# A change to a kernel

A Trainium2 kernel in Tile. Each change is traced through the code before it is run; then its result is given, and at the end why.

## The inputs

The reference program's inputs, by name, type and shape:

~~~text
x: float32 [128, 64, 128]
cond_1024: float32 [128, 128]
ctx_1024: float32 [128, 64, 128]
L0_xcond_adaln_w: float32 [128, 768]
L0_xcond_adaln_b: float32 [768]
L0_xcond_qkv_w: float32 [128, 384]
L0_xcond_qkv_b: float32 [384]
L0_xcond_sa_proj_w: float32 [128, 128]
L0_xcond_sa_proj_b: float32 [128]
L0_xcond_q_w: float32 [128, 128]
L0_xcond_q_b: float32 [128]
L0_xcond_kv_w: float32 [128, 256]
L0_xcond_kv_b: float32 [256]
L0_xcond_ca_proj_w: float32 [128, 128]
L0_xcond_ca_proj_b: float32 [128]
L0_xcond_fc1_w: float32 [128, 512]
L0_xcond_fc1_b: float32 [512]
L0_xcond_fc2_w: float32 [512, 128]
L0_xcond_fc2_b: float32 [128]
L1_xcond_Wq: float32 [128, 128]
L1_xcond_bq: float32 [128]
L1_xcond_Wkv: float32 [128, 256]
L1_xcond_bkv: float32 [256]
L1_xcond_Wp: float32 [128, 128]
L1_xcond_bp: float32 [128]
L1_xcond_Wss_q: float32 [128, 256]
L1_xcond_bss_q: float32 [256]
L1_xcond_Wss_kv: float32 [128, 256]
L1_xcond_bss_kv: float32 [256]
L2_xcond_W_mod: float32 [128, 768]
L2_xcond_b_mod: float32 [768]
L2_xcond_W_qkv: float32 [128, 384]
L2_xcond_b_qkv: float32 [384]
L2_xcond_W_proj: float32 [128, 128]
L2_xcond_b_proj: float32 [128]
L2_xcond_W_qc: float32 [128, 128]
L2_xcond_b_qc: float32 [128]
L2_xcond_W_kvc: float32 [128, 256]
L2_xcond_b_kvc: float32 [256]
L2_xcond_W_cproj: float32 [128, 128]
L2_xcond_b_cproj: float32 [128]
L2_xcond_W_mlp1: float32 [128, 512]
L2_xcond_b_mlp1: float32 [512]
L2_xcond_W_mlp2: float32 [512, 128]
L2_xcond_b_mlp2: float32 [128]
L3_xcond_ln_gamma: float32 [128]
L3_xcond_ln_beta: float32 [128]
L3_xcond_Wq: float32 [128, 128]
L3_xcond_Wk: float32 [128, 128]
L3_xcond_Wv: float32 [128, 128]
L3_xcond_router_W: float32 [384, 3]
L3_xcond_router_b: float32 [3]
L3_xcond_e_w1: float32 [3, 384, 256]
L3_xcond_e_b1: float32 [3, 256]
L3_xcond_e_w2: float32 [3, 256, 128]
L3_xcond_e_b2: float32 [3, 128]
L3_xcond_gate_w1: float32 [384, 128]
L3_xcond_gate_b1: float32 [128]
L3_xcond_gate_w2: float32 [128, 128]
L3_xcond_gate_b2: float32 [128]
L3_xcond_out_w: float32 [128, 128]
L3_xcond_out_b: float32 [128]
~~~

## The kernel

This version passes the check below.

~~~python
from contextlib import ExitStack
import concourse.bass as bass
import concourse.tile as tile
from concourse import mybir
from concourse.bass import ts
from concourse.masks import make_identity
from concourse._compat import with_exitstack
F32 = mybir.dt.float32
AF = mybir.ActivationFunctionType
ALU = mybir.AluOpType
AX = mybir.AxisListType
PSUM = bass.MemoryType.PSUM
P = 128
NST = 16
TT = 4
NB = 8
L = 64
NT = TT * P
HD = 8
_VECS = [
    ("L0_xcond_adaln_b", 6), ("L0_xcond_qkv_b", 3), ("L0_xcond_sa_proj_b", 1),
    ("L0_xcond_q_b", 1), ("L0_xcond_kv_b", 2), ("L0_xcond_fc1_b", 4), ("L0_xcond_fc2_b", 1),
    ("L1_xcond_bq", 1), ("L1_xcond_bkv", 2), ("L1_xcond_bss_q", 2), ("L1_xcond_bss_kv", 2),
    ("L2_xcond_b_mod", 6), ("L2_xcond_b_qkv", 3), ("L2_xcond_b_proj", 1),
    ("L2_xcond_b_qc", 1), ("L2_xcond_b_kvc", 2), ("L2_xcond_b_mlp1", 4), ("L2_xcond_b_mlp2", 1),
    ("L3_xcond_ln_gamma", 1), ("L3_xcond_ln_beta", 1), ("L3_xcond_e_b1", 6),
    ("L3_xcond_gate_b1", 1), ("L3_xcond_gate_b2", 1), ("L3_xcond_out_b", 1),
]
_NVEC = sum(n for _, n in _VECS)
_ROW = {}
for _name, _n in _VECS:
    _ROW[_name] = sum(n for _, n in _VECS[: len(_ROW)])
_WTS = {
    "L0_xcond_adaln_w": (1, 768), "L0_xcond_qkv_w": (1, 384), "L0_xcond_sa_proj_w": (1, 128),
    "L0_xcond_q_w": (1, 128), "L0_xcond_kv_w": (1, 256), "L0_xcond_ca_proj_w": (1, 128),
    "L0_xcond_fc1_w": (1, 512), "L0_xcond_fc2_w": (4, 128),
    "L1_xcond_Wss_q": (1, 256), "L1_xcond_Wss_kv": (1, 256), "L1_xcond_Wq": (1, 128),
    "L1_xcond_Wkv": (1, 256), "L1_xcond_Wp": (1, 128),
    "L2_xcond_W_mod": (1, 768), "L2_xcond_W_qkv": (1, 384), "L2_xcond_W_proj": (1, 128),
    "L2_xcond_W_qc": (1, 128), "L2_xcond_W_kvc": (1, 256), "L2_xcond_W_cproj": (1, 128),
    "L2_xcond_W_mlp1": (1, 512), "L2_xcond_W_mlp2": (4, 128),
    "L3_xcond_Wq": (1, 128), "L3_xcond_Wk": (1, 128), "L3_xcond_Wv": (1, 128),
    "L3_xcond_router_W": (3, 3), "L3_xcond_e_w1": (9, 256), "L3_xcond_e_w2": (6, 128),
    "L3_xcond_gate_w1": (3, 128), "L3_xcond_gate_w2": (1, 128), "L3_xcond_out_w": (1, 128),
}
_RAW = [
    "x", "cond_1024", "ctx_1024", *_WTS,
    "L0_xcond_ca_proj_b", "L1_xcond_bp", "L2_xcond_b_cproj", "L3_xcond_router_b", "L3_xcond_e_b2",
]
@with_exitstack
def tile_kernel(ctx: ExitStack, tc: tile.TileContext, a: dict, out: bass.AP):
    nc = tc.nc
    V, S, G, T = nc.vector, nc.scalar, nc.gpsimd, nc.tensor
    cp = ctx.enter_context(tc.tile_pool(name="cp", bufs=1))
    def const(shape, name):
        return cp.tile(shape, F32, tag=name, name=name)
    x_d = a["x"].rearrange("b n c -> (b n) c").rearrange("(s t p) c -> s p t c", t=TT, p=P)
    ctx_d = a["ctx_1024"].rearrange("b n c -> (b n) c").rearrange("(s t p) c -> s p t c", t=TT, p=P)
    out_d = out.rearrange("b n c -> (b n) c").rearrange("(s t p) c -> s p t c", t=TT, p=P)
    cond = const([P, P], "cond")
    nc.sync.dma_start(cond, a["cond_1024"])
    vec_rows = const([_NVEC, P], "vec_rows")
    nc.scalar.dma_start(vec_rows, a["vecs"])
    mask = const([P, 4], "mask")
    nc.scalar.dma_start(mask, a["mask"])
    w = {}
    def load_weights(prefix, pool=cp):
        for name, (k, n) in _WTS.items():
            if name.startswith(prefix):
                t = pool.tile([P, k, n], F32, tag=name, name=name)
                src = a[name]
                if len(src.shape) == 3:
                    src = src.rearrange("e c n -> (e c) n")
                nc.sync.dma_start(t, src.rearrange("(k p) n -> p k n", p=P))
                w[name] = t
    xs = [const([P, TT, P], f"x{s}") for s in range(NST)]
    def load_groups(which):
        for s in which:
            nc.sync.dma_start(xs[s], x_d[s])
    load_weights("L0_xcond_adaln")
    load_groups((0, 1))
    load_weights(("L0_xcond_qkv", "L0_xcond_sa"))
    load_groups((2, 3))
    load_weights(("L0_xcond_q_", "L0_xcond_kv", "L0_xcond_ca", "L0_xcond_f"))
    load_groups(range(4, NST))
    load_weights("L1")
    load_weights("L2")
    load_weights(("L3_xcond_W", "L3_xcond_r", "L3_xcond_g", "L3_xcond_o"))
    row_bias = {}
    for name, n in (("L0_xcond_ca_proj_b", P), ("L1_xcond_bp", P), ("L2_xcond_b_cproj", P), ("L3_xcond_router_b", 3)):
        t = const([P, n], name)
        nc.scalar.dma_start(t, a[name].rearrange("(o n) -> o n", o=1).broadcast_to([P, n]))
        row_bias[name] = t
    e_b2 = const([3, P], "e_b2")
    nc.scalar.dma_start(e_b2, a["L3_xcond_e_b2"])
    ident = const([P, P], "ident")
    make_identity(nc, ident)
    nhalf = const([P, TT], "nhalf")
    G.memset(nhalf, -0.5)
    stack = ExitStack()
    mp = stack.enter_context(tc.tile_pool(name="mp", bufs=1))
    dp = ctx.enter_context(tc.tile_pool(name="dp", bufs=1, space=bass.MemoryType.DRAM))
    pools = (
        stack.enter_context(tc.tile_pool(name="wk", bufs=2)),
        stack.enter_context(tc.tile_pool(name="mm", bufs=2, space=PSUM)),
        stack.enter_context(tc.tile_pool(name="sc", bufs=1, space=PSUM)),
        stack.enter_context(tc.tile_pool(name="pt", bufs=1, space=PSUM)),
    )
    def mm(name):
        return pools[1].tile([P, 512], F32, tag="mm", name=name)
    vbds = [mp.tile([P, NB, 8, 32], F32, tag=f"vbd{i}", name=f"vbd{i}") for i in range(2)]
    def clear(t):
        G.memset(t, 0.0)
        G.memset(t[0:L, :, :, 16:17], 1.0)
        G.memset(t[L:P, :, :, 17:18], 1.0)
    vec = const([P, _NVEC], "vec")
    vec1 = const([P, _NVEC], "vec1")
    condT = const([P, P], "condT")
    scT = const([P, P], "scT")
    mods = {}
    def col(name, i=0):
        r = _ROW[name] + i
        return vec[:, r : r + 1]
    proj_bias = {}
    def modulations(wname, bname, n, scales):
        mods[wname] = const([P, n, P], "mod_" + wname)
        def part(which):
            pm = mm("pm")
            for j, i in enumerate(which):
                T.matmul(pm[:, ts(j, P)], w[wname][:, 0, ts(i, P)], scT, start=True, stop=True)
            for j, i in enumerate(which):
                r = _ROW[bname] + i
                b = (vec1 if i in scales else vec)[:, r : r + 1]
                V.tensor_scalar_add(mods[wname][:, i, :], pm[:, ts(j, P)], b)
        return [lambda q=q: part(range(q, min(q + 2, n))) for q in range(0, n, 2)]
    def folded_column(wp, bp, bv, i):
        pb = mm("pb")
        T.matmul(pb[:, 0:1], w[wp][:, 0], col(bv, i), start=True, stop=True)
        t = const([P, 1], "pb_" + wp)
        V.tensor_add(t, pb[:, 0:1], col(bp))
        proj_bias[wp] = t
    gates = {}
    def gate_table(wmod, wp):
        table = dp.tile([2, P, P], F32, tag="gate_" + wp, name="gate_" + wp)
        rows = const([P, 2, P], "gate_rows")
        gb = const([P, P], "gate_bias")
        V.tensor_scalar_mul(gb, mods[wmod][:, 2, :], proj_bias[wp])
        pg = mm("pg")
        for i, src in enumerate((mods[wmod][:, 2, :], gb)):
            T.transpose(pg[:, ts(i, P)], src, ident)
        V.tensor_copy(rows, pg[:, 0 : 2 * P].rearrange("p (i c) -> p i c", i=2))
        nc.sync.dma_start(table.rearrange("i b c -> b i c"), rows)
        gates[wp] = table
    def folded_row(wp, bp, bv):
        bvs = const([P, P], "bvs")
        V.tensor_copy(bvs, col(bv, 1).broadcast_to([P, P]))
        pb = mm("pb")
        T.matmul(pb[:, :P], bvs, w[wp][:, 0], start=True, stop=True)
        V.tensor_add(row_bias[bp], row_bias[bp], pb[:, :P])
        proj_bias[wp] = row_bias[bp]
    def condition():
        pc = mm("pc")
        T.transpose(pc[:, :P], cond, ident)
        V.tensor_copy(condT, pc[:, :P])
        S.activation(scT, pc[:, :P], AF.Silu)
        pv = mm("pv")
        T.transpose(pv[:, :_NVEC], vec_rows, ident[:_NVEC, :_NVEC])
        V.tensor_copy(vec, pv[:, :_NVEC])
        V.tensor_scalar_add(vec1, vec, 1.0)
    first_mods = modulations("L0_xcond_adaln_w", "L0_xcond_adaln_b", 6, (1, 4))
    def first_tables():
        folded_column("L0_xcond_sa_proj_w", "L0_xcond_sa_proj_b", "L0_xcond_qkv_b", 2)
        gate_table("L0_xcond_adaln_w", "L0_xcond_sa_proj_w")
        folded_row("L0_xcond_ca_proj_w", "L0_xcond_ca_proj_b", "L0_xcond_kv_b")
    later_tables = [
        *modulations("L1_xcond_Wss_kv", "L1_xcond_bss_kv", 2, (0,)),
        *modulations("L1_xcond_Wss_q", "L1_xcond_bss_q", 2, (0,)),
        *modulations("L2_xcond_W_mod", "L2_xcond_b_mod", 6, (1, 4)),
        lambda: folded_row("L1_xcond_Wp", "L1_xcond_bp", "L1_xcond_bkv"),
        lambda: folded_column("L2_xcond_W_proj", "L2_xcond_b_proj", "L2_xcond_b_qkv", 2),
        lambda: gate_table("L2_xcond_W_mod", "L2_xcond_W_proj"),
        lambda: folded_row("L2_xcond_W_cproj", "L2_xcond_b_cproj", "L2_xcond_b_kvc"),
    ]
    def mod(name, i, s):
        return mods[name][:, i, ts(s, NB)].unsqueeze(2).broadcast_to([P, NB, L])
    def by_batch(t):
        return t.rearrange("p (b l) -> p b l", b=NB)
    ctx_rs = {eps: const([P, NST, TT], f"ctx_rs{i}") for i, eps in enumerate((1e-5, 1e-6))}
    ctx_nb = {eps: const([P, NST, TT], f"ctx_nb{i}") for i, eps in enumerate((1e-5, 1e-6))}
    def stats(pool, src, mv):
        st = pool.tile([P, TT, 6], F32, tag="st", name="st")
        for t in range(TT):
            V.bn_stats(st[:, t, :], src[:, t, :])
        for t in range(TT):
            V.bn_aggr(mv[:, t, :], st[:, t, :])
    def inv_std(pool, mv, eps, tag="rs"):
        rs = pool.tile([P, TT], F32, tag=tag, name=tag)
        return power(rs, mv, eps)
    def power(rs, mv, eps):
        G.tensor_scalar(rs, mv[:, :, 1], eps, 1.0, ALU.add, ALU.mult)
        G.tensor_tensor(rs, rs, nhalf, ALU.pow)
        return rs
    def stats_of(pool, src, eps):
        mv = pool.tile([P, TT, 2], F32, tag="mv", name="mv")
        stats(pool, src, mv)
        return mv, inv_std(pool, mv, eps)
    def transposed(psum, src):
        ps = psum.tile([P, 512], F32, tag="mm", name="psT")
        for t in range(TT):
            T.transpose(ps[:, ts(t, P)], src[:, t, :], ident)
        return ps
    def modulated(pool, ps, name, scale, shift, s, tag="xm"):
        xm = pool.tile([P, NT], F32, tag=tag, name=tag)
        V.tensor_tensor(by_batch(xm), by_batch(ps), mod(name, scale, s), ALU.mult)
        G.tensor_tensor(by_batch(xm), by_batch(xm), mod(name, shift, s), ALU.add)
        return xm
    def modulated_by_act(pool, ps, name, scale, shift, s, tag="xm"):
        xm = pool.tile([P, NT], F32, tag=tag, name=tag)
        for b in range(NB):
            k = NB * s + b
            S.activation(
                xm[:, ts(b, L)], ps[:, ts(b, L)], AF.Identity,
                bias=mods[name][:, shift, k : k + 1], scale=mods[name][:, scale, k : k + 1],
            )
        return xm
    def normed_by_pool(pool, src, mv, rs, tag):
        nmu = pool.tile([P, TT], F32, tag="nmu" + tag, name="nmu")
        G.tensor_scalar(nmu, mv[:, :, 0], -1.0, 0.0, ALU.mult, ALU.add)
        xn = pool.tile([P, TT, P], F32, tag=tag, name=tag)
        for t in range(TT):
            G.tensor_scalar(
                xn[:, t, :], src[:, t, :], nmu[:, t : t + 1], rs[:, t : t + 1], ALU.add, ALU.mult
            )
        return xn
    def copied(pool, ps, tag):
        t = pool.tile([P, NT], F32, tag=tag, name=tag)
        S.copy(t, ps)
        return t
    turn = [0]
    def prepare(pools, at):
        pool, psum = pools[:2]
        s, layer = at["s"], at["layer"]
        eps = 1e-5 if layer == "L1c" else 1e-6
        cross = layer[2] == "c"
        if cross:
            c = pool.tile([P, TT, P], F32, tag="c", name="c", bufs=3)
            nc.sync.dma_start(c, ctx_d[s])
        yield
        mv, rs = stats_of(pool, xs[s], eps)
        yield
        xn = normed_by_pool(pool, xs[s], mv, rs, "xn")
        if cross:
            cn = c
            if layer != "L0c":
                cn = pool.tile([P, TT, P], F32, tag="cn", name="cn", bufs=1)
                for t in range(TT):
                    S.activation(
                        cn[:, t, :], c[:, t, :], AF.Identity,
                        bias=ctx_nb[eps][:, s, t : t + 1], scale=ctx_rs[eps][:, s, t : t + 1],
                    )
        yield
        if layer == "L1c":
            kv_in = modulated_by_act(pool, transposed(psum, cn), "L1_xcond_Wss_kv", 0, 1, s, "cm")
        elif cross:
            kv_in = copied(pool, transposed(psum, cn), "cm")
        else:
            q_in = kv_in = modulated_by_act(pool, transposed(psum, xn), at["wmod"], 1, 0, s)
        yield
        if not cross:
            pass
        elif layer == "L1c":
            q_in = modulated(pool, transposed(psum, xn), "L1_xcond_Wss_q", 0, 1, s)
        else:
            q_in = copied(pool, transposed(psum, xn), "xm")
        yield
        pk = psum.tile([P, 512], F32, tag="mm", name="pk")
        T.matmul(pk, at["wk"], kv_in, start=True, stop=True)
        kT = pool.tile([P, NT], F32, tag="kT", name="kT")
        S.activation(kT, pk, AF.Identity, bias=at["bk"])
        i = turn[0] % 2
        turn[0] += 1
        vbd = vbds[i]
        kbd = pool.tile([P, 4, NB, L], F32, tag="kbd", name="kbd")
        for j in range(4):
            G.tensor_scalar(
                kbd[:, j], by_batch(kT), mask[:, j : j + 1], 1.0, ALU.mult, ALU.mult
            )
        yield
        pq = psum.tile([P, 512], F32, tag="mm", name="pq")
        T.matmul(pq, at["wq"], q_in, start=True, stop=True)
        qT = pool.tile([P, NT], F32, tag="qT", name="qT")
        S.activation(qT, pq, AF.Identity, bias=at["bq"])
        yield
        wv_pair = at["wv"].rearrange("p (i j d) -> p j i d", j=2, d=HD)
        pvv = psum.tile([P, NB, L], F32, tag="mm", name="pvv")
        for b in range(NB):
            for j in range(2):
                T.matmul(
                    pvv[ts(j, L), b, :], kv_in[:, ts(b, L)], wv_pair[:, j],
                    start=True, stop=True,
                )
        pv4 = pvv.rearrange("p b (i d) -> p b i d", d=HD)
        S.copy(vbd[0:L, :, :, 0:HD], pv4[0:L])
        S.copy(vbd[L:P, :, :, HD : 2 * HD], pv4[L:P])
        at.update(qT=qT, kbd=kbd, vbd=vbd)
    def scores(pools, at, u):
        pool, _, psc, _ = pools
        qT, kbd = at["qT"], at["kbd"]
        sc = psc.tile([P, 4, 512], F32, tag="sc", name="sc")
        for t2 in range(2):
            for h in range(2):
                b = 4 * u + 2 * t2 + h
                for g in range(4):
                    T.matmul(
                        sc[ts(h, L), g, ts(t2, 256)],
                        qT[ts(g, 32), ts(b, L)],
                        kbd[ts(g, 32), :, b, :],
                        start=True, stop=True,
                    )
        mx = pool.tile([P, 32], F32, tag="mx", name="mx")
        V.tensor_reduce(mx, sc.rearrange("p g (m k) -> p (g m) k", k=L), AX.X, ALU.max)
        e = pool.tile([P, 32, L], F32, tag="e", name="e")
        V.tensor_tensor(
            e, sc.rearrange("p g (m k) -> p (g m) k", k=L),
            mx.unsqueeze(2).broadcast_to([P, 32, L]), ALU.subtract,
        )
        return e
    def turned(pools, e, eT, gg):
        pp = pools[3].tile([P, 2, 512], F32, tag="pt", name="pp")
        e6 = e.rearrange("p (g t i j) k -> p g t i (j k)", g=4, t=2, i=2)
        for g2 in range(2):
            for i in range(2):
                for t2 in range(2):
                    for h in range(2):
                        T.transpose(
                            pp[:, h, ts(4 * g2 + 2 * i + t2, L)],
                            e6[ts(h, L), 2 * gg + g2, t2, i], ident[ts(h, L), ts(h, L)],
                        )
        S.activation(eT[:, gg], pp, AF.Exp, scale=HD ** -0.5)
    def weighted(pools, at, u, eT):
        pool, psum = pools[:2]
        po = psum.tile([P, 2, 256], F32, tag="mm", name="po")
        e7 = eT.rearrange("p a h (g i t q) -> p a h g i t q", g=2, i=2, t=2)
        for i in range(2):
            for t2 in range(2):
                for h in range(2):
                    for g in range(4):
                        T.matmul(
                            po[ts(g, 32), i, ts(2 * t2 + h, L)],
                            at["vbd"][:, 4 * u + 2 * t2 + h, 2 * g + i, :],
                            e7[:, g // 2, h, g % 2, i, t2, :],
                            start=True, stop=True,
                        )
        if u == 0:
            at["o"] = pool.tile([P, 2, NT], F32, tag="o", name="o")
        S.copy(at["o"][:, :, ts(u, 256)], po)
    def finish(pools, at):
        pool, psum = pools[:2]
        s, o = at["s"], at["o"]
        cross = at["layer"][2] == "c"
        sums = dp.tile([16, NT], F32, tag="sums", name="sums", bufs=2)
        for g in range(4):
            nc.sync.dma_start(
                sums[ts(g, 4), :].rearrange("(i j) t -> j i t", i=2),
                o[32 * g + 16 : 32 * g + 18, :, :],
            )
        rc = pool.tile([P, L], F32, tag="rc", name="rc")
        nc.sync.dma_start(rc, sums.rearrange("h (c t) -> (h c) t", t=L))
        for g in range(4):
            nc.sync.dma_start(o[32 * g + 16 : 32 * g + 32, 0, :], o[32 * g : 32 * g + 16, 1, :])
        yield
        V.reciprocal(rc, rc)
        recs = dp.tile([16, NT], F32, tag="recs", name="recs", bufs=2)
        nc.sync.dma_start(recs.rearrange("h (c t) -> (h c) t", t=L), rc)
        rb = pool.tile([P, NT], F32, tag="rb", name="rb", bufs=1)
        nc.sync.dma_start(rb, recs.unsqueeze(1).broadcast_to([16, HD, NT]))
        if not cross:
            gt = []
            for i in range(2):
                t = pool.tile([P, TT, P], F32, tag=f"gt{i}", name="gt")
                for h in range(2):
                    r = gates[at["wp"]][i].rearrange("(s t h) c -> s h t c", t=TT, h=2)[s, h]
                    nc.sync.dma_start(t[ts(h, L)], r.unsqueeze(0).broadcast_to([L, TT, P]))
                gt.append(t)
        yield
        oT = pool.tile([P, NT], F32, tag="oT", name="oT", bufs=1)
        G.tensor_tensor(oT, o[:, 0, :], rb, ALU.mult)
        bias = proj_bias[at["wp"]].unsqueeze(1).broadcast_to([P, TT, P]) if cross else gt[1]
        G.tensor_tensor(xs[s], xs[s], bias, ALU.add)
        yield
        py = psum.tile([P, TT, P], F32, tag="mm", name="py")
        for t in range(TT):
            T.matmul(py[:, t, :], oT[:, ts(t, P)], w[at["wp"]][:, 0], start=True, stop=True)
        if cross:
            V.tensor_add(xs[s], xs[s], py)
        else:
            y = pool.tile([P, TT, P], F32, tag="y", name="y")
            V.tensor_tensor(y, py, gt[0], ALU.mult)
            G.tensor_tensor(xs[s], xs[s], y, ALU.add)
    def attend(pools, ats):
        n = len(ats)
        prep = [prepare(pools, at) for at in ats]
        fin = [finish(pools, at) for at in ats]
        def go(gens, i):
            if 0 <= i < n:
                next(gens[i], None)
        def ahead(*which):
            for i in which:
                go(prep, i)
        heads = [
            lambda: ahead(0, 1, 2, 0, 1, 0, 1),
            lambda: ahead(0, 0, 0, 0, 0),
            lambda: ahead(2, 1, 1, 2, 3, 3),
        ]
        halves = [dict(at=at, u=u) for at in ats for u in range(2)]
        def step(k):
            i, u = divmod(k, 2)
            now, last, past = (
                halves[k - d] if 0 <= k - d < 2 * n else None for d in range(3)
            )
            if u == 0:
                go(prep, i + 4)
            if now:
                now["e"] = scores(pools, now["at"], now["u"])
            if last:
                last["eT"] = pools[0].tile([P, 2, 2, 512], F32, tag="eT", name="eT")
                turned(pools, last["e"], last["eT"], 0)
            if past:
                weighted(pools, past["at"], past["u"], past["eT"])
            if u == 0:
                go(fin, i - 3)
                go(prep, i + 1)
            else:
                go(prep, i + 1)
            if last:
                turned(pools, last["e"], last["eT"], 1)
            if u == 0:
                go(prep, i + 2)
                go(fin, i - 2)
                go(prep, i + 3)
            else:
                go(prep, i + 1)
                go(prep, i + 2)
                go(fin, i - 1)
                go(fin, i - 2)
                go(prep, i + 4)
        return heads, [lambda k=k: step(k) for k in range(2 * n + 5)]
    def attention_of(s, layer):
        if layer[2] == "s":
            wmod, wqkv, bqkv, wp = {
                "L0s": ("L0_xcond_adaln_w", "L0_xcond_qkv_w", "L0_xcond_qkv_b", "L0_xcond_sa_proj_w"),
                "L2s": ("L2_xcond_W_mod", "L2_xcond_W_qkv", "L2_xcond_b_qkv", "L2_xcond_W_proj"),
            }[layer]
            m = w[wqkv][:, 0]
            return dict(
                s=s, layer=layer, wmod=wmod, wp=wp, wq=m[:, 0:P], bq=col(bqkv, 0),
                wk=m[:, P : 2 * P], bk=col(bqkv, 1), wv=m[:, 2 * P : 3 * P],
            )
        wq, bq, wkv, bkv, wp = {
            "L0c": (
                "L0_xcond_q_w", "L0_xcond_q_b", "L0_xcond_kv_w", "L0_xcond_kv_b",
                "L0_xcond_ca_proj_w",
            ),
            "L1c": ("L1_xcond_Wq", "L1_xcond_bq", "L1_xcond_Wkv", "L1_xcond_bkv", "L1_xcond_Wp"),
            "L2c": (
                "L2_xcond_W_qc", "L2_xcond_b_qc", "L2_xcond_W_kvc", "L2_xcond_b_kvc",
                "L2_xcond_W_cproj",
            ),
        }[layer]
        m = w[wkv][:, 0]
        return dict(
            s=s, layer=layer, wp=wp, wq=w[wq][:, 0], bq=col(bq), wk=m[:, 0:P], bk=col(bkv, 0),
            wv=m[:, P : 2 * P],
        )
    def measure_context(s):
        pool = pools[0]
        c = pool.tile([P, TT, P], F32, tag="c", name="c", bufs=3)
        nc.sync.dma_start(c, ctx_d[s])
        mv = pool.tile([P, TT, 2], F32, tag="mvc", name="mvc")
        stats(pool, c, mv)
        nmu = pool.tile([P, TT], F32, tag="nmuc", name="nmuc")
        G.tensor_scalar(nmu, mv[:, :, 0], -1.0, 0.0, ALU.mult, ALU.add)
        for eps in ctx_rs:
            rs = power(ctx_rs[eps][:, s], mv, eps)
            G.tensor_tensor(ctx_nb[eps][:, s], nmu, rs, ALU.mult)
    def mlp(wmod, w1, b1, w2, b2, beside):
        pool, psum, psc, ppt = pools
        def measure(d):
            d["mv"], d["rs"] = stats_of(pool, xs[d["s"]], 1e-6)
        def norm(d):
            d["xn"] = normed_by_pool(pool, xs[d["s"]], d["mv"], d["rs"], "xn")
        def enter(d):
            d["xm"] = modulated(pool, transposed(psum, d["xn"]), wmod, 4, 3, d["s"])
            d["h"] = pool.tile([P, 4, NT], F32, tag="e", name="h")
        def hidden(d, f):
            if f == 0:
                d["ph"] = psc.tile([P, 4, 512], F32, tag="sc", name="ph")
            ph = d["ph"][:, f]
            T.matmul(ph, w[w1][:, 0, ts(f, P)], d["xm"], start=True, stop=True)
            S.activation(d["h"][:, f, :], ph, AF.Gelu_apprx_tanh, bias=col(b1, f))
        def output(d, f):
            if f == 0:
                if not pys:
                    pys.append(ppt.tile([P, 2, 512], F32, tag="pt", name="py"))
                d["py"] = pys[0][:, d["s"] % 2]
            T.matmul(d["py"], w[w2][:, f, :], d["h"][:, f, :], start=f == 0, stop=f == 3)
        def gate(d):
            d["y"] = pool.tile([P, NT], F32, tag="y", name="y")
            V.scalar_tensor_tensor(
                by_batch(d["y"]), by_batch(d["py"]), col(b2), mod(wmod, 5, d["s"]),
                ALU.add, ALU.mult,
            )
        def leave(d):
            pt = psum.tile([P, 512], F32, tag="mm", name="psB")
            for t in range(TT):
                T.transpose(pt[:, ts(t, P)], d["y"][:, ts(t, P)], ident)
            V.tensor_add(xs[d["s"]], xs[d["s"]], pt.rearrange("p (t c) -> p t c", t=TT))
        ds = [dict(s=s) for s in range(NST)]
        def go(f, j, *more):
            if 0 <= j < NST:
                f(ds[j], *more)
        pys = []
        def head():
            go(measure, 0)
            go(norm, 0)
            go(measure, 1)
        def turn(j):
            go(norm, j + 2)
            go(hidden, j, 0)
            go(output, j - 1, 0)
            go(enter, j + 1)
            go(hidden, j, 1)
            go(output, j - 1, 1)
            go(measure, j + 3)
            go(hidden, j, 2)
            go(output, j - 1, 2)
            if 0 <= j < NST:
                beside(j)
            go(hidden, j, 3)
            go(output, j - 1, 3)
            go(leave, j - 2)
            go(gate, j - 1)
        return head, [lambda j=j: turn(j) for j in range(-1, NST + 2)]
    def kept(shape, name, tag=None):
        return cp.tile(shape, F32, tag=tag or name, name=name)
    k3 = {}
    def l3_loads():
        pool = pools[0]
        e_w1 = a["L3_xcond_e_w1"].rearrange("e (k p) n -> p e k n", p=P)
        k3["w_1"] = kept([P, 3, 256], "w_1", "L0_xcond_adaln_w")
        k3["raw1"] = pool.tile([P, 6, 256], F32, tag="kbd", name="raw1")
        for ex in range(3):
            nc.sync.dma_start(k3["raw1"][:, 2 * ex : 2 * ex + 2], e_w1[:, ex, 1:3])
        k3["raw2"] = pool.tile([P, 6, P], F32, tag="eT", name="raw2")
        nc.sync.dma_start(
            k3["raw2"], a["L3_xcond_e_w2"].rearrange("e (k p) n -> p (e k) n", p=P)
        )
        for ex in range(3):
            nc.sync.dma_start(k3["w_1"][:, ex], e_w1[:, ex, 0])
        r = _ROW["L3_xcond_gate_b2"]
        k3["g_b2"] = kept([P, P], "g_b2")
        nc.sync.dma_start(k3["g_b2"], a["vecs"][r : r + 1, :].broadcast_to([P, P]))
        r = _ROW["L3_xcond_out_b"]
        k3["out_b"] = kept([1, P], "out_b")
        nc.sync.dma_start(k3["out_b"], a["vecs"][r : r + 1, :])
        k3["r_b"] = kept([P, 1], "r_b")
        G.memset(k3["r_b"], 0.0)
        for t in range(TT):
            nc.sync.dma_start(
                k3["r_b"][32 * t : 32 * t + 3, :],
                a["L3_xcond_router_b"].rearrange("(n o) -> n o", o=1),
            )
        k3["three"] = kept([1, TT, 32], "three")
        G.memset(k3["three"], 0.0)
        G.memset(k3["three"][:, :, 0:3], 1.0)
        k3["b2p"] = kept([P, TT, 32], "b2p")
        G.memset(k3["b2p"], 0.0)
        k3["rw"] = kept([P, 3, 32], "rw")
        G.memset(k3["rw"], 0.0)
        k3["b_2o"] = kept([P, TT, P], "b_2o", "L0_xcond_fc1_w")
        G.memset(k3["b_2o"], 0.0)
        for i in range(2):
            k3[f"pd{i}"] = kept([P, TT, P], f"pd{i}", ("L0_xcond_fc2_w", "L0_xcond_qkv_w")[i])
            G.memset(k3[f"pd{i}"], 0.0)
            k3[f"pr{i}"] = kept([P, TT, 32], f"pr{i}")
            G.memset(k3[f"pr{i}"], 0.0)
        k3["w_qk"] = kept([P, P], "w_qk")
        k3["w_gev"] = kept([P, P], "w_gev")
        k3["w_ev"] = kept([P, 3, 256], "w_ev", "L2_xcond_W_mod")
        k3["w_2o"] = kept([P, 6, P], "w_2o", "mod_L0_xcond_adaln_w")
        k3["ab"] = kept([P, 7, P], "ab")
        k3["ra"] = kept([P, NST, 2], "ra")
    def l3_turned():
        p = mm("ps")
        for i, n in enumerate("qkv"):
            T.transpose(p[:, ts(i, P)], w["L3_xcond_W" + n][:, 0], ident)
        T.transpose(p[:, 3 * P : 3 * P + 3], e_b2, ident[0:3, 0:3])
        k3["wT"] = pools[0].tile([P, 3, P], F32, tag="oT", name="wT", bufs=1)
        V.tensor_copy(k3["wT"], p[:, 0 : 3 * P].rearrange("p (i c) -> p i c", i=3))
        V.tensor_copy(
            k3["b2p"][:, :, 0:3], p[:, 3 * P : 3 * P + 3].unsqueeze(1).broadcast_to([P, TT, 3])
        )
    def l3_small():
        p, wT, rw = mm("ps"), k3["wT"], k3["rw"]
        T.matmul(p[:, 0:P], wT[:, 0], wT[:, 1], start=True, stop=True)
        T.matmul(
            p[:, P : 2 * P], wT[:, 2], w["L3_xcond_gate_w1"][:, 1, :], start=True, stop=True
        )
        T.matmul(
            p[:, 2 * P : 2 * P + 3], wT[:, 2], w["L3_xcond_router_W"][:, 1, :],
            start=True, stop=True,
        )
        V.tensor_copy(k3["w_qk"], p[:, 0:P])
        V.tensor_copy(k3["w_gev"], p[:, P : 2 * P])
        V.tensor_copy(rw[:, 1, 0:3], p[:, 2 * P : 2 * P + 3])
        V.tensor_copy(rw[:, 0, 0:3], w["L3_xcond_router_W"][:, 0, :])
        V.tensor_copy(rw[:, 2, 0:3], w["L3_xcond_router_W"][:, 2, :])
    def l3_evidence(exs):
        p = mm("ps")
        for i, ex in enumerate(exs):
            T.matmul(
                p[:, ts(i, 256)], k3["wT"][:, 2], k3["raw1"][:, 2 * ex, :], start=True, stop=True
            )
        for i, ex in enumerate(exs):
            V.tensor_copy(k3["w_ev"][:, ex, :], p[:, ts(i, 256)])
    def l3_second(qs, part):
        p, n = mm("ps"), len(qs)
        if part == 0:
            for i, q in enumerate(qs):
                T.transpose(p[:, ts(i, P)], k3["raw2"][:, q, :], ident)
            k3["w2T"] = pools[0].tile([P, 4, P], F32, tag="o", name="w2T")
            dst = k3["w2T"][:, 0:n]
        else:
            for i, q in enumerate(qs):
                T.matmul(
                    p[:, ts(i, P)], k3["w2T"][:, i], w["L3_xcond_out_w"][:, 0],
                    start=True, stop=True,
                )
            dst = k3["w_2o"][:, qs[0] : qs[0] + n]
        V.tensor_copy(dst, p[:, 0 : n * P].rearrange("p (i c) -> p i c", i=n))
    def l3_bias():
        p = mm("ps")
        T.matmul(
            p[:, :P], k3["b2p"].rearrange("p t e -> p (t e)"), w["L3_xcond_out_w"][:, 0],
            start=True, stop=False,
        )
        T.matmul(
            p[:, :P], k3["three"].rearrange("p t e -> p (t e)"), k3["out_b"],
            start=False, stop=True,
        )
        for t in range(TT):
            V.tensor_copy(k3["b_2o"][ts(t, 32), t, :], p[ts(t, 32), :P])
    def l3_anchor(qs):
        p = mm("ps")
        for i, q in enumerate(qs):
            if q < 6:
                lhs = k3["raw1"][:, 2 * (q // 2) + 1, ts(q % 2, P)]
            else:
                lhs = w["L3_xcond_gate_w1"][:, 2, :]
            T.matmul(p[:, ts(i, P)], lhs, condT, start=True, stop=True)
        for i, q in enumerate(qs):
            b = col("L3_xcond_e_b1", q) if q < 6 else col("L3_xcond_gate_b1")
            V.tensor_scalar_add(k3["ab"][:, q, :], p[:, ts(i, P)], b)
    def l3_router():
        p = mm("ps")
        for t in range(TT):
            T.matmul(
                p[ts(t, 32), 0:32], k3["rw"][:, 2, :],
                condT.rearrange("c (s b) -> c s b", b=NB)[:, :, 2 * t : 2 * t + 2],
                start=True, stop=True,
            )
        V.tensor_scalar_add(k3["ra"].rearrange("p s b -> p (s b)"), p[:, 0:32], k3["r_b"])
    l3_parts = [
        l3_loads, l3_turned, l3_small, lambda: l3_evidence((0, 1)), lambda: l3_evidence((2,)),
        lambda: l3_second((0, 1, 2, 3), 0), lambda: l3_second((0, 1, 2, 3), 1),
        lambda: l3_second((4, 5), 0), lambda: l3_second((4, 5), 1), l3_bias,
        lambda: l3_anchor((0, 1)), lambda: l3_anchor((2, 3)), lambda: l3_anchor((4, 5, 6)),
        l3_router,
    ]
    groups = range(NST)
    def stages():
        first, steps_1 = attend(
            pools, [attention_of(s, layer) for layer in ("L0s", "L0c") for s in groups]
        )
        second, steps_2 = attend(
            pools, [attention_of(s, layer) for layer in ("L1c", "L2s", "L2c") for s in groups]
        )
        def beside_0(j):
            measure_context(j)
            if j < len(later_tables):
                later_tables[j]()
        def beside_2(j):
            if j == 0 or 0 < j - 2 < len(l3_parts):
                l3_parts[max(j - 2, 0)]()
        head_0, turns_0 = mlp(
            "L0_xcond_adaln_w", "L0_xcond_fc1_w", "L0_xcond_fc1_b", "L0_xcond_fc2_w",
            "L0_xcond_fc2_b", beside_0,
        )
        head_2, turns_2 = mlp(
            "L2_xcond_W_mod", "L2_xcond_W_mlp1", "L2_xcond_b_mlp1", "L2_xcond_W_mlp2",
            "L2_xcond_b_mlp2", beside_2,
        )
        last = 4
        def side_by_side(xs_, ys_):
            for i in range(max(len(xs_), len(ys_))):
                for z in (xs_, ys_):
                    if i < len(z):
                        z[i]()
        condition()
        clear(vbds[0])
        first[0]()
        clear(vbds[1])
        first_mods[0]()
        first[1]()
        first[2]()
        steps_1[0]()
        first_mods[1]()
        first_mods[2]()
        first_tables()
        for f in steps_1[1:-last]:
            f()
        head_0()
        side_by_side(steps_1[-last:], turns_0[:last])
        for f in turns_0[last:-2]:
            f()
        side_by_side(second, turns_0[-2:])
        for f in steps_2[:-last]:
            f()
        head_2()
        side_by_side(steps_2[-last:], turns_2[:last])
        for f in turns_2[last:]:
            f()
    with tc.manual_schedule():
        stages()
    stack.close()
    def layer_3(pool, pmm, ph_pool, po_pool):
        def mm(name):
            return pmm.tile([P, 512], F32, tag="mm", name=name)
        def sb(shape, tag, bufs=2):
            return pool.tile(shape, F32, tag=tag, name=tag, bufs=bufs)
        def load(d):
            s = d["s"]
            d["c"] = sb([P, TT, P], "c", 3)
            nc.sync.dma_start(d["c"], ctx_d[s])
            d["mv"], d["rs"] = stats_of(pool, xs[s], 1e-5)
        def norm(d):
            d["xn"] = normed_by_pool(pool, xs[d["s"]], d["mv"], d["rs"], "xn")
        def nx(d):
            ps = transposed(pmm, d["xn"])
            d["nx"] = sb([P, NT], "nx", 3)
            S.activation(
                d["nx"], ps, AF.Identity, bias=col("L3_xcond_ln_beta"),
                scale=col("L3_xcond_ln_gamma"),
            )
        def context(d):
            ps = transposed(pmm, d["c"])
            d["cT"] = sb([P, NT], "cT")
            S.copy(d["cT"], ps)
        def queries(d):
            ps = mm("pq")
            T.matmul(ps, k3["w_qk"], d["nx"], start=True, stop=True)
            d["qT"] = sb([P, NT], "qT")
            S.copy(d["qT"], ps)
        def score(d):
            ps = mm("psc")[:, : TT * L].rearrange("p (t k) -> p t k", t=TT)
            for t in range(TT):
                for h in range(2):
                    r = ts(2 * t + h, L)
                    T.matmul(ps[ts(h, L), t, :], d["qT"][:, r], d["cT"][:, r], start=True, stop=True)
            mx = sb([P, TT], "mx")
            V.tensor_reduce(mx, ps, AX.X, ALU.max)
            e = d["e"] = sb([P, TT, L], "e")
            V.tensor_tensor(e, ps, mx.unsqueeze(2).broadcast_to([P, TT, L]), ALU.subtract)
        def weights(d):
            e = d["e"]
            S.activation(e, e, AF.Exp, scale=P ** -0.5)
            sm = sb([P, TT], "sm")
            V.tensor_reduce(sm, e, AX.X, ALU.add)
            V.reciprocal(sm, sm)
            pd = d["pd"] = k3["pd%d" % (d["s"] % 2)]
            for h in range(2):
                r = ts(h, L)
                G.tensor_tensor(
                    pd[r, :, r], e[r], sm[r].unsqueeze(2).broadcast_to([L, TT, L]), ALU.mult
                )
        def turn_weights(d):
            ps = transposed(pmm, d["pd"])
            d["pT"] = sb([P, NT], "pT")
            S.copy(d["pT"], ps)
        def evidence(d):
            ps = mm("pu")
            for t in range(TT):
                T.matmul(
                    ps[:, ts(t, P)], d["c"][:, t, :], d["pT"][:, ts(t, P)], start=True, stop=True
                )
            d["u"] = sb([P, NT], "u", 3)
            S.copy(d["u"], ps)
        def router(d):
            ps = mm("pr")
            for i, src in enumerate((d["nx"], d["u"])):
                for t in range(TT):
                    T.matmul(
                        ps[ts(t, 32), 0:P], k3["rw"][:, i, :], src[:, ts(t, P)],
                        start=i == 0, stop=i == 1,
                    )
            d["lgT"] = sb([P, 2, L], "lgT")
            V.tensor_tensor(
                d["lgT"], ps[:, 0:P].rearrange("p (h l) -> p h l", h=2),
                k3["ra"][:, d["s"], :].unsqueeze(2).broadcast_to([P, 2, L]), ALU.add,
            )
        def logits(d):
            ps = mm("pl")
            T.transpose(ps[:, 0:P], d["lgT"].rearrange("p h l -> p (h l)"), ident)
            lv = ps[:, 0:P].rearrange("p (t e) -> p t e", t=TT)[:, :, 0:3]
            lm = sb([P, TT], "lm")
            V.tensor_reduce(lm, lv, AX.X, ALU.max)
            d["lg"] = sb([P, TT, 3], "lg")
            V.tensor_tensor(d["lg"], lv, lm.unsqueeze(2).broadcast_to([P, TT, 3]), ALU.subtract)
        def shares(d):
            lg = d["lg"]
            S.activation(lg, lg, AF.Exp)
            lm = sb([P, TT], "ls")
            V.tensor_reduce(lm, lg, AX.X, ALU.add)
            V.reciprocal(lm, lm)
            pr = d["pr"] = k3["pr%d" % (d["s"] % 2)]
            V.tensor_tensor(
                pr[:, :, 0:3], lg, lm.unsqueeze(2).broadcast_to([P, TT, 3]), ALU.mult
            )
        def turn_shares(d):
            ps = mm("pp")
            T.transpose(ps[:, 0:P], d["pr"].rearrange("p t e -> p (t e)"), ident)
            d["prT"] = sb([P, P], "prT")
            S.copy(d["prT"], ps[:, 0:P])
        def hidden(d, q):
            ps = ph_pool.tile([P, 512], F32, tag="ph", name="ph")
            if q < 6:
                wn = k3["w_1"][:, q // 2, ts(q % 2, P)]
                we = k3["w_ev"][:, q // 2, ts(q % 2, P)]
            else:
                wn, we = w["L3_xcond_gate_w1"][:, 0, :], k3["w_gev"]
            T.matmul(ps, wn, d["nx"], start=True, stop=False)
            T.matmul(ps, we, d["u"], start=False, stop=True)
            h = sb([P, NT], f"h{q}")
            V.tensor_tensor(
                by_batch(h), by_batch(ps),
                k3["ab"][:, q, ts(d["s"], NB)].unsqueeze(2).broadcast_to([P, NB, L]), ALU.add,
            )
            S.activation(h, h, AF.Silu)
            d[q] = h
        def gate(d):
            ps = mm("pg")
            for t in range(TT):
                T.matmul(
                    ps[:, ts(t, P)], d[6][:, ts(t, P)], w["L3_xcond_gate_w2"][:, 0],
                    start=True, stop=True,
                )
            g = d["g"] = sb([P, TT, P], "g")
            V.tensor_tensor(
                g, ps.rearrange("p (t c) -> p t c", t=TT),
                k3["g_b2"].unsqueeze(1).broadcast_to([P, TT, P]), ALU.add,
            )
            S.activation(g, g, AF.Tanh, scale=0.5)
            G.tensor_scalar(g, g, 0.5, 0.5, ALU.mult, ALU.add)
            d["acc"] = sb([P, TT, P], "acc")
        def output(d, t):
            po = po_pool.tile([P, 4, P], F32, tag="po", name="po")
            for ex in range(3):
                for r in range(2):
                    q = 2 * ex + r
                    T.matmul(
                        po[:, ex, :], d[q][:, ts(t, P)], k3["w_2o"][:, q, :], start=r == 0, stop=r == 1
                    )
            T.matmul(po[:, 3, :], d["prT"], k3["b_2o"][:, t, :], start=True, stop=True)
            acc = d["acc"][:, t, :]
            S.activation(acc, po[:, 0, :], AF.Identity, scale=d["pr"][:, t, 0:1])
            for ex in (1, 2):
                V.scalar_tensor_tensor(
                    acc, po[:, ex, :], d["pr"][:, t, ex : ex + 1], acc, ALU.mult, ALU.add
                )
            V.tensor_add(acc, po[:, 3, :], acc)
        def store(d):
            acc = d["acc"]
            G.tensor_tensor(acc, acc, d["g"], ALU.mult)
            G.tensor_tensor(acc, acc, xs[d["s"]], ALU.add)
            nc.sync.dma_start(out_d[d["s"]], acc)
        ds = [dict(s=s) for s in range(NST)]
        def go(f, j, *more):
            if 0 <= j < NST:
                f(ds[j], *more)
        go(load, 0)
        go(norm, 0)
        go(load, 1)
        for j in range(-2, NST):
            a_, b_, c_ = j, j + 1, j + 2
            go(norm, c_ + 1)
            go(hidden, a_, 6)
            go(turn_weights, b_)
            go(hidden, a_, 0)
            go(nx, c_)
            go(hidden, a_, 1)
            go(evidence, b_)
            go(hidden, a_, 2)
            go(context, c_)
            go(hidden, a_, 3)
            go(router, b_)
            go(hidden, a_, 4)
            go(queries, c_)
            go(hidden, a_, 5)
            go(logits, b_)
            go(score, c_)
            go(load, c_ + 2)
            go(gate, a_)
            go(output, a_, 0)
            go(shares, b_)
            go(weights, c_)
            go(output, a_, 1)
            go(output, a_, 2)
            go(turn_shares, b_)
            go(output, a_, 3)
            go(store, a_)
    with ExitStack() as stack:
        pool = stack.enter_context(tc.tile_pool(name="wk", bufs=2))
        pmm = stack.enter_context(tc.tile_pool(name="mm", bufs=3, space=PSUM))
        ph_pool = stack.enter_context(tc.tile_pool(name="ph", bufs=3, space=PSUM))
        po_pool = stack.enter_context(tc.tile_pool(name="po", bufs=2, space=PSUM))
        with tc.manual_schedule():
            layer_3(pool, pmm, ph_pool, po_pool)
def kernel(**inputs):
    import numpy as _np
    import concourse.bacc as _bacc
    import concourse.tile as _tile
    from concourse import mybir as _mybir
    from concourse.bass_utils import run_bass_kernel_spmd as _run
    given = {name: _np.ascontiguousarray(inputs[name]) for name in _RAW}
    given["vecs"] = _np.concatenate([_np.asarray(inputs[n]).reshape(-1, P) for n, _ in _VECS])
    given["mask"] = _np.repeat(_np.tile(_np.eye(4, dtype=_np.float32), (4, 1)), HD, axis=0)
    nc = _bacc.Bacc("TRN2", target_bir_lowering=False, num_devices=1)
    arrays, args = {}, {}
    for name, v in given.items():
        arrays[f"in_{name}_dram"] = v
        args[name] = nc.dram_tensor(
            f"in_{name}_dram", v.shape, _mybir.dt.from_np(v.dtype), kind="ExternalInput"
        ).ap()
    shape = given["x"].shape
    out = nc.dram_tensor("out_0_dram", shape, F32, kind="ExternalOutput").ap()
    with _tile.TileContext(nc) as tc:
        tile_kernel(tc, args, out)
    r = _run(nc, [arrays], core_ids=[0])
    return r.results[0]["out_0_dram"]
~~~

## The check

Each version is built for the chip and then run in the instruction-level simulator with its race detector on. The run must end, and the outputs must be finite and agree with the reference within bounds. A version can fail by a data race, a semaphore race, a deadlock, NaN or inf, wrong values, a read of memory that it has not written, or a refusal by the build. The simulator fills memory that was never written with NaN and refuses most reads of bytes that still belong to an earlier tile. Tile gives a tile its slot at its first write; tiles of one tag take their slots in the order in which the code first writes them, while other ready work may be reordered; a deadlock over slots is found when the kernel is built.

## Change 1, to the kernel above

~~~diff
--- before.py
+++ after.py
@@ -100,12 +100,25 @@
     stack = ExitStack()
     mp = stack.enter_context(tc.tile_pool(name="mp", bufs=1))
     dp = ctx.enter_context(tc.tile_pool(name="dp", bufs=1, space=bass.MemoryType.DRAM))
-    pools = (
+    pools = [
         stack.enter_context(tc.tile_pool(name="wk", bufs=2)),
         stack.enter_context(tc.tile_pool(name="mm", bufs=2, space=PSUM)),
-        stack.enter_context(tc.tile_pool(name="sc", bufs=1, space=PSUM)),
-        stack.enter_context(tc.tile_pool(name="pt", bufs=1, space=PSUM)),
-    )
+        None,
+        None,
+    ]
+    psum_of = [None]
+    def take_psum(*which):
+        if psum_of[0] is not None:
+            psum_of[0].close()
+        psum_of[0] = ExitStack()
+        for i, (name, bufs) in enumerate(which):
+            pools[2 + i] = psum_of[0].enter_context(
+                tc.tile_pool(name=name, bufs=bufs, space=PSUM)
+            )
+    def psum_for_attention():
+        take_psum(("sc", 1), ("pt", 1))
+    def psum_for_mlp():
+        take_psum(("ph", 4), ("py", 2))
     def mm(name):
         return pools[1].tile([P, 512], F32, tag="mm", name=name)
     vbds = [mp.tile([P, NB, 8, 32], F32, tag=f"vbd{i}", name=f"vbd{i}") for i in range(2)]
@@ -358,6 +371,14 @@
         pool, psum = pools[:2]
         s, o = at["s"], at["o"]
         cross = at["layer"][2] == "c"
+        if not cross:
+            gt = []
+            for i in range(2):
+                t = pool.tile([P, TT, P], F32, tag=f"gt{i}", name="gt")
+                for h in range(2):
+                    r = gates[at["wp"]][i].rearrange("(s t h) c -> s h t c", t=TT, h=2)[s, h]
+                    nc.sync.dma_start(t[ts(h, L)], r.unsqueeze(0).broadcast_to([L, TT, P]))
+                gt.append(t)
         sums = dp.tile([16, NT], F32, tag="sums", name="sums", bufs=2)
         for g in range(4):
             nc.sync.dma_start(
@@ -374,14 +395,6 @@
         nc.sync.dma_start(recs.rearrange("h (c t) -> (h c) t", t=L), rc)
         rb = pool.tile([P, NT], F32, tag="rb", name="rb", bufs=1)
         nc.sync.dma_start(rb, recs.unsqueeze(1).broadcast_to([16, HD, NT]))
-        if not cross:
-            gt = []
-            for i in range(2):
-                t = pool.tile([P, TT, P], F32, tag=f"gt{i}", name="gt")
-                for h in range(2):
-                    r = gates[at["wp"]][i].rearrange("(s t h) c -> s h t c", t=TT, h=2)[s, h]
-                    nc.sync.dma_start(t[ts(h, L)], r.unsqueeze(0).broadcast_to([L, TT, P]))
-                gt.append(t)
         yield
         oT = pool.tile([P, NT], F32, tag="oT", name="oT", bufs=1)
         G.tensor_tensor(oT, o[:, 0, :], rb, ALU.mult)
@@ -408,9 +421,11 @@
             for i in which:
                 go(prep, i)
         heads = [
-            lambda: ahead(0, 1, 2, 0, 1, 0, 1),
-            lambda: ahead(0, 0, 0, 0, 0),
-            lambda: ahead(2, 1, 1, 2, 3, 3),
+            lambda: ahead(0, 1, 2),
+            lambda: ahead(0),
+            lambda: ahead(1, 0),
+            lambda: ahead(0, 0, 1, 2),
+            lambda: ahead(0, 1, 1, 2, 0, 0, 3, 3),
         ]
         halves = [dict(at=at, u=u) for at in ats for u in range(2)]
         def step(k):
@@ -474,7 +489,7 @@
         )
     def measure_context(s):
         pool = pools[0]
-        c = pool.tile([P, TT, P], F32, tag="c", name="c", bufs=3)
+        c = pool.tile([P, TT, P], F32, tag="cm", name="c")
         nc.sync.dma_start(c, ctx_d[s])
         mv = pool.tile([P, TT, 2], F32, tag="mvc", name="mvc")
         stats(pool, c, mv)
@@ -484,25 +499,22 @@
             rs = power(ctx_rs[eps][:, s], mv, eps)
             G.tensor_tensor(ctx_nb[eps][:, s], nmu, rs, ALU.mult)
     def mlp(wmod, w1, b1, w2, b2, beside):
-        pool, psum, psc, ppt = pools
+        pool, psum = pools[:2]
         def measure(d):
             d["mv"], d["rs"] = stats_of(pool, xs[d["s"]], 1e-6)
         def norm(d):
             d["xn"] = normed_by_pool(pool, xs[d["s"]], d["mv"], d["rs"], "xn")
         def enter(d):
             d["xm"] = modulated(pool, transposed(psum, d["xn"]), wmod, 4, 3, d["s"])
-            d["h"] = pool.tile([P, 4, NT], F32, tag="e", name="h")
         def hidden(d, f):
             if f == 0:
-                d["ph"] = psc.tile([P, 4, 512], F32, tag="sc", name="ph")
-            ph = d["ph"][:, f]
+                d["h"] = pool.tile([P, 4, NT], F32, tag="e", name="h")
+            ph = pools[2].tile([P, 512], F32, tag="ph", name="ph")
             T.matmul(ph, w[w1][:, 0, ts(f, P)], d["xm"], start=True, stop=True)
             S.activation(d["h"][:, f, :], ph, AF.Gelu_apprx_tanh, bias=col(b1, f))
         def output(d, f):
             if f == 0:
-                if not pys:
-                    pys.append(ppt.tile([P, 2, 512], F32, tag="pt", name="py"))
-                d["py"] = pys[0][:, d["s"] % 2]
+                d["py"] = pools[3].tile([P, 512], F32, tag="py", name="py")
             T.matmul(d["py"], w[w2][:, f, :], d["h"][:, f, :], start=f == 0, stop=f == 3)
         def gate(d):
             d["y"] = pool.tile([P, NT], F32, tag="y", name="y")
@@ -519,18 +531,20 @@
         def go(f, j, *more):
             if 0 <= j < NST:
                 f(ds[j], *more)
-        pys = []
-        def head():
-            go(measure, 0)
-            go(norm, 0)
-            go(measure, 1)
+        heads = [
+            lambda: go(measure, 0),
+            lambda: go(norm, 0),
+            lambda: go(measure, 1),
+            lambda: (go(enter, 0), go(norm, 1)),
+            lambda: go(measure, 2),
+        ]
         def turn(j):
             go(norm, j + 2)
             go(hidden, j, 0)
             go(output, j - 1, 0)
-            go(enter, j + 1)
             go(hidden, j, 1)
             go(output, j - 1, 1)
+            go(enter, j + 1)
             go(measure, j + 3)
             go(hidden, j, 2)
             go(output, j - 1, 2)
@@ -538,9 +552,9 @@
                 beside(j)
             go(hidden, j, 3)
             go(output, j - 1, 3)
+            go(gate, j - 1)
             go(leave, j - 2)
-            go(gate, j - 1)
-        return head, [lambda j=j: turn(j) for j in range(-1, NST + 2)]
+        return heads, [lambda j=j: turn(j) for j in range(NST + 2)]
     def kept(shape, name, tag=None):
         return cp.tile(shape, F32, tag=tag or name, name=name)
     k3 = {}
@@ -692,46 +706,60 @@
         def beside_2(j):
             if j == 0 or 0 < j - 2 < len(l3_parts):
                 l3_parts[max(j - 2, 0)]()
-        head_0, turns_0 = mlp(
+        heads_0, turns_0 = mlp(
             "L0_xcond_adaln_w", "L0_xcond_fc1_w", "L0_xcond_fc1_b", "L0_xcond_fc2_w",
             "L0_xcond_fc2_b", beside_0,
         )
-        head_2, turns_2 = mlp(
+        heads_2, turns_2 = mlp(
             "L2_xcond_W_mod", "L2_xcond_W_mlp1", "L2_xcond_b_mlp1", "L2_xcond_W_mlp2",
             "L2_xcond_b_mlp2", beside_2,
         )
-        last = 4
-        def side_by_side(xs_, ys_):
-            for i in range(max(len(xs_), len(ys_))):
-                for z in (xs_, ys_):
-                    if i < len(z):
-                        z[i]()
+        last = 5
+        def into_mlp(steps, heads, turns):
+            n = len(heads)
+            for f, g in zip(steps[-last - 2 - n : -last - 2], heads):
+                f()
+                g()
+            for f in steps[-last - 2 : -last + 1]:
+                f()
+            psum_for_mlp()
+            for f, g in zip(turns, steps[-last + 1 :]):
+                f()
+                g()
+            return turns[last - 1 :]
         condition()
         clear(vbds[0])
         first[0]()
         clear(vbds[1])
         first_mods[0]()
-        first[1]()
-        first[2]()
+        for f in first[1:]:
+            f()
+        psum_for_attention()
         steps_1[0]()
         first_mods[1]()
         first_mods[2]()
         first_tables()
-        for f in steps_1[1:-last]:
+        n = last + 2 + len(heads_0)
+        for f in steps_1[1:-n]:
             f()
-        head_0()
-        side_by_side(steps_1[-last:], turns_0[:last])
-        for f in turns_0[last:-2]:
+        rest = into_mlp(steps_1, heads_0, turns_0)
+        n_ = len(second)
+        for f in rest[: -2 - n_]:
             f()
-        side_by_side(second, turns_0[-2:])
-        for f in steps_2[:-last]:
+        for f, g in zip(rest[-2 - n_ : -2], second):
             f()
-        head_2()
-        side_by_side(steps_2[-last:], turns_2[:last])
-        for f in turns_2[last:]:
+            g()
+        rest[-2]()
+        psum_for_attention()
+        steps_2[0]()
+        rest[-1]()
+        for f in steps_2[1:-n]:
+            f()
+        for f in into_mlp(steps_2, heads_2, turns_2):
             f()
     with tc.manual_schedule():
         stages()
+    psum_of[0].close()
     stack.close()
     def layer_3(pool, pmm, ph_pool, po_pool):
         def mm(name):
~~~

### Trace

1. The hunks, in order.
   - `pools` becomes a list. `take_psum` closes and opens PSUM pools: `sc`+`pt` for attention, `ph`(4)+`py`(2) for the MLP.
   - `finish`: the `gt0`/`gt1` loads move from the second stage to the first.
   - `heads` of `attend`: three lists become five.
   - `measure_context`: tag `c` (3 bufs) becomes `cm` (2 bufs).
   - `mlp`: `ph` is one bank per f, `py` is one bank per group, and `h` is made in `hidden`. `enter(j+1)` now follows `output(j-1, 1)`, and `gate` precedes `leave`. Five heads are listed, and turns start at j=0.
   - `stages`: `last = 5` and `into_mlp`; the second heads are paired with turns 11..15; `psum_of[0].close()` comes before `stack.close()`.

2. PSUM space. `mm` has 2 banks. `sc` is [P,4,512] fp32, 4 banks, and `pt` is 2 banks, total 8. For the MLP, 2+4+2 = 8. Both sums fit the 8 banks that the Trainium skill's PSUM page gives. Each `ph` matmul writes 512 fp32 columns, one bank. Closed.

3. Is a closed pool used later? `attend` makes 2n+5 steps, k=0..2n+4. `scores` runs while k ≤ 2n-1, `turned` (`pools[3]`) while k ≤ 2n, and `weighted` (`mm`) while k ≤ 2n+1. `steps[-last - 2 : -last + 1]` is `steps[-7:-4]`, k=2n-2, 2n-1, 2n. `psum_for_mlp()` follows, so the last `turned` is already issued. The other way: turn 16 does `output(15)` and `gate(15)`, then `psum_for_attention()`; turn 17 only does `leave(15)` from `mm`. `scores` and `turned` read the list at call time. Closed.

4. The `gt` move. For attention m, `finish` gets its four `next` calls at k=2m+3, 2m+4, 2m+5 and 2m+6. `gt0` is now written at 2m+3 and last read at 2m+6; m+2 writes it at 2m+7. Two slots suffice. The earliest use is k=3, after `first_tables()`, which fills `gates` and the DRAM table. Closed.

5. Head counts. Old calls: prep 0 eight, prep 1 five, prep 2 three, prep 3 two. New: 0 gets 1+1+1+2+3=8, 1 gets 1+1+1+2=5, 2 gets 3, 3 gets 2. Equal, so the steady steps meet the same generator states.

6. Second heads beside turns 11..15, for wk tags with two slots.
   - `mv`: turn 12 leaves mv15 and head 1 adds A0. Turn 13 `norm(15)` frees mv15; head 2 adds A1, then frees A0 at its stage 3.
   - `xn`: turn 13 leaves xn15 and head 2 adds A0. Turn 14 `enter(15)` frees xn15; head 3 reads A0 and then writes A1.
   - `xm`: turn 14 leaves xm15 and head 3 adds A0. Turn 15 frees xm15, and head 4 writes A1 before A0 is read at stage 7, so two are live.
   - `cm`: A0 is live while `measure_context(15)` takes the other slot; that one is finished before A1.
   - `cn` (1 slot): head 3 reads cn0 in stage 4 before `1` writes cn1; head 4 reads cn1 before `2` writes cn2.
   - `c` (3 slots): c3 comes in head 4, after c0's last read in head 2.
   All close.

7. MLP heads beside k=2n-7..2n-3. Attention n-1 does stage 3 at 2n-8, stage 5 at 2n-5 and stage 7 at 2n-3. `norm(0)` after 2n-6 puts xn0 beside xn of n-1: two live. `enter(0)` after 2n-4 puts xm0 beside xm of n-1: two live. `norm(1)` comes when xn of n-1 is free. `y`: turn j writes y_{j-1} with y_{j-2} still live and y_{j-3} read in turn j-1. Closed.

8. L3 preparation now runs relative to a shifted turn list. Old pairing: steps k=2n+1..2n+4, each followed by turns j=-1,0,1,2. New pairing: `for f, g in zip(turns, steps[-last + 1 :])` calls the turn first:
   - turn 0, k=2n+1
   - turn 1, k=2n+2
   - turn 2, k=2n+3
   - turn 3, k=2n+4

   `beside_2(0)` runs `l3_loads`. `raw2` takes a slot of `eT`: the live one is the half written at k=2n and read at 2n+1, so two are live and it fits. `raw1` takes `kbd`, idle after 2n-1. The recycled weight tags there hold L0 tables or `L2_xcond_W_mod`, already consumed; closed.

9. Does `beside_2(3)` fit? `0 < j - 2 < len(l3_parts)` holds with j=3, so `l3_parts[1]`, `l3_turned`, runs in turn 3. It has
   `k3["wT"] = pools[0].tile([P, 3, P], F32, tag="oT", name="wT", bufs=1)` and `V.tensor_copy(k3["wT"], ...)`.
   `finish` has `oT = pool.tile([P, NT], F32, tag="oT", name="oT", bufs=1)` in the same wk pool. For m=n-1, stage 3 writes it at k=2(n-1)+5=2n+3, and stage 4 reads it in `T.matmul(py[:, t, :], oT[:, ts(t, P)], ...)` at k=2n+4. In code order: oT written (2n+3), wT first written (turn 3), oT last read (2n+4). One slot cannot serve both.

10. Check of the fin count at the end: k=2n+1 has u=1, i=n, `go(fin, i - 1)` is stage 1; k=2n+2 has i=n+1, `go(fin, i - 2)`, stage 2; k=2n+3, `go(fin, i - 2)` with i=n+1, stage 3; k=2n+4 has i=n+2, `go(fin, i - 3)`, stage 4. The counts agree.

11. Can anything break the wait? The V copy into wT waits for release of oT, which waits for the four `py` matmuls. `py` needs an `mm` slot. The two tiles before it are `ps` of `l3_turned`, whose reader is the blocked V copy, and `psB` of `leave(1)`, whose reader `V.tensor_add` stands behind that copy on the same VectorE queue, strict FIFO by the Trainium skill's PSUM page. Everything is under `tc.manual_schedule()`, with the copy ahead of the step that would free its slot. So copy → oT release → py → mm slot → copy is a cycle. The old order ran turn 3 after all steps, which is why it had no such cycle. The L0 transition runs `beside_0`, which has no `oT`.

12. Ranking: the only fault found is the slot cycle on `oT` in the last transition, independent of data and timing. The slot allocation meets it while the kernel is being built, before any value is computed. The forecast is a deadlock.

Verdict before the run: it deadlocks (chance of passing: 4 in 100).

### Result

The version deadlocked.

~~~text
DeadlockException: Deadlock detected!
Tile wT_24513 (needed by I-24514, InstTensorCopy from kernel.py::613) is waiting for a slot of tag 'oT' of pool 'wk' (bufs=1); all of that tag's slots are held by oT_24463.
Tile py_24528 (needed by I-24529, InstMatmult from kernel.py::406) is waiting for a slot of tag 'mm' of pool 'mm' (bufs=2); all of that tag's slots are held by psB_24522, ps_24508.
If the tiles on a line above must be live at the same time, raise bufs= for their tag or give some of them another tag.
  line 974, in kernel: with _tile.TileContext(nc) as tc:
~~~

## Trying a fix

Steps 9 and 11 found this fault: wT_24513 waits for the one 'oT' slot held by oT_24463, while py_24528 waits for 'mm', held by psB_24522 and ps_24508. wT needs a slot free before step 2n+4; `gt0`, unused by L2c, supplies one and keeps the new pairing.

~~~diff
--- before.py
+++ after.py
@@ -610,5 +610,5 @@
             T.transpose(p[:, ts(i, P)], w["L3_xcond_W" + n][:, 0], ident)
         T.transpose(p[:, 3 * P : 3 * P + 3], e_b2, ident[0:3, 0:3])
-        k3["wT"] = pools[0].tile([P, 3, P], F32, tag="oT", name="wT", bufs=1)
+        k3["wT"] = pools[0].tile([P, 3, P], F32, tag="gt0", name="wT")
         V.tensor_copy(k3["wT"], p[:, 0 : 3 * P].rearrange("p (i c) -> p i c", i=3))
         V.tensor_copy(
~~~

The last `gt0` tiles belong to L2s and are read long before turn 3, so the copy into wT no longer waits for the `py` matmuls. Both `mm` slots then drain and py gets one. wT takes 1536 bytes per partition in a slot already sized for 2048, so wk does not grow. `raw1`, `raw2` and `w2T` take slots whose last readers are issued earlier. What remains is a later fault in the new PSUM pools or the L3 part that the deadlock hid. Chance of passing: 90 in 100.

The patched version passed the check.

The pass confirms the slot cycle as the cause, and in the simulator nothing behind it fails; the patched version was not run on a chip. The retag cures the fault for the check and adds no wait on the last attention's `oT`. It gives up nothing of the change. Another place to mend is the last transition's pairing, with each step called before its turn; that was not run. Each hunk of the change was run only with the others.

## Why change 1 failed

Under `tc.manual_schedule()` a tile's first write must not stand ahead of the read that frees its slot, if that read needs something queued behind the write. Here the write is a VectorE copy, and that queue is strict FIFO by the Trainium skill's PSUM page. Before the change the four paired turns were -1, 0, 1 and 2, so the shared one-buffer tag was safe through order alone.

On a chip. The build stops while the instructions are being ordered, so no program exists and nothing reaches a chip.

The trace in hindsight. The forecast was right. Steps 8, 9 and 11 decided it, with the stage counts of step 10, and those four hold. Recounted: 2n+5 steps, `steps[-4:]` as k=2n+1 to 2n+4, stages of `finish` at 2m+3 to 2m+6, and eight, five, three and two head calls. The pass of the patched version, in which only the tag of `wT` and its buffer count differ, supports the closures of steps 2 to 8 in the simulator. No step rested on left-out lines.

To carry over. When a software-pipelined tail is paired anew with the next phase, recompute, for each tag that a side job borrows, which tile must give up the slot and whether the side job's first write falls before that tile's last reader. If it does, check whether that reader waits, through a PSUM slot as here or in any other way, on work queued behind that write on the same engine.
